# Self-attention softmax spread over an extra slot: tile step schedule, exponentials in two halves, and the slot numbers on all engines

A Trainium2 kernel in raw Bass, reviewed for correctness before it was run.

## The reference

~~~python
import numpy as np
import jax
import jax.numpy as jnp
def _softmax(x, axis=-1):
    return jax.nn.softmax(x, axis=axis)
def _gelu(x):
    return jax.nn.gelu(x, approximate=True)
def _silu(x):
    return jax.nn.silu(x)
def _sigmoid(x):
    return jax.nn.sigmoid(x)
def _layernorm(x, axis=-1, eps=1e-05):
    m = jnp.mean(x, axis=axis, keepdims=True)
    v = jnp.var(x, axis=axis, keepdims=True)
    return (x - m) / jnp.sqrt(v + eps)
def _scatter_add(tgt, idx, src, axis=0):
    return tgt.at[idx].add(src)
def _segment_sum(src, seg, n):
    return jax.ops.segment_sum(src, seg, n)
kernel_name = 'mk_perceiver_d1_seqx_r2_e246e9'
def setup_inputs(seed: int=0):
    np.random.seed(seed)
    _w = jnp.asarray
    def _rec_inputs():
        import jax
        import jax.numpy as jnp
        _rk = jax.random.key(seed)
        x = 7.22e-05 + 1 * jax.random.normal(jax.random.fold_in(_rk, 1), (8, 64, 512), jnp.float32)
        _lenS = 64 - jax.random.randint(jax.random.fold_in(_rk, 7), (8,), 0, max(1, 64 // 4) + 1, jnp.int32)
        _lenS2 = 1601 - jax.random.randint(jax.random.fold_in(_rk, 8), (8,), 0, max(1, 1601 // 4) + 1, jnp.int32)
        _ctx_1024P = jax.random.normal(jax.random.fold_in(_rk, 11), (8, 16, 512), jnp.float32)
        _ctx_1024c = jax.random.dirichlet(jax.random.fold_in(_rk, 511), 0.3 * jnp.ones((16,), jnp.float32), (8, 1601))
        _ctx_1024t = jnp.einsum('bsk,bkd->bsd', _ctx_1024c, _ctx_1024P)
        _ctx_1024t = _ctx_1024t * jax.lax.rsqrt(jnp.mean(jnp.square(_ctx_1024t)) + 1e-12) * 0.953939
        ctx_1024 = 4.13588e-05 + 0.999923 * (_ctx_1024t + 0.3 * jax.random.normal(jax.random.fold_in(_rk, 611), (8, 1601, 512), jnp.float32))
        return (x, ctx_1024)
    x, ctx_1024 = _rec_inputs()
    def _L0_xattn_setup():
        import jax, jax.numpy as jnp
        import numpy as np
        B, SQ, SKV, E, H = (4, 1024, 1024, 512, 16)
        HD = E // H
        def stablemax(x):
            s = jnp.where(x >= 0, x + 1.0, 1.0 / (1.0 - x))
            return s / jnp.sum(s, axis=-1, keepdims=True)
        key = jax.random.key(seed)
        ks = jax.random.split(key, 6)
        scale = 1.0 / np.sqrt(E)
        return {'query': jax.random.normal(ks[0], (B, SQ, E), jnp.float32), 'key_value': jax.random.normal(ks[1], (B, SKV, E), jnp.float32), 'Wq': jax.random.normal(ks[2], (E, E), jnp.float32) * scale, 'bq': jnp.zeros((E,), jnp.float32), 'Wk': jax.random.normal(ks[3], (E, E), jnp.float32) * scale, 'bk': jnp.zeros((E,), jnp.float32), 'Wv': jax.random.normal(ks[4], (E, E), jnp.float32) * scale, 'bv': jnp.zeros((E,), jnp.float32), 'Wo': jax.random.normal(ks[5], (E, E), jnp.float32) * scale, 'bo': jnp.zeros((E,), jnp.float32)}
    _L0_xattn_all = _L0_xattn_setup()
    _L0_xattn_in = {k: v for k, v in _L0_xattn_all.items() if k in ('Wq', 'bq', 'Wk', 'bk', 'Wv', 'bv', 'Wo', 'bo')}
    del _L0_xattn_all
    def _L0_attn_setup():
        import jax, jax.numpy as jnp
        import numpy as np
        B, T, C = (4, 1024, 512)
        NQ, D = (8, C // 8)
        key = jax.random.key(seed)
        ks = jax.random.split(key, 6)
        s = 0.02
        return {'x': jax.random.normal(ks[0], (B, T, C), dtype=jnp.float32), 'Wk': jax.random.normal(ks[1], (C, D), dtype=jnp.float32) * s, 'Wv': jax.random.normal(ks[2], (C, D), dtype=jnp.float32) * s, 'Wq': jax.random.normal(ks[3], (NQ, C, D), dtype=jnp.float32) * s, 'Wp': jax.random.normal(ks[4], (NQ * D, C), dtype=jnp.float32) * s, 'bp': jnp.zeros((C,), dtype=jnp.float32)}
    _L0_attn_all = _L0_attn_setup()
    _L0_attn_in = {k: v for k, v in _L0_attn_all.items() if k in ('Wk', 'Wv', 'Wq', 'Wp', 'bp')}
    del _L0_attn_all
    def _L0_ffn_setup():
        import jax, jax.numpy as jnp
        import numpy as np
        D_MODEL = 512
        HIDDEN = 2048
        NUM_EXPERTS = 8
        TOP_K = 2
        NUM_SHARED = 2
        def _gelu(x):
            return jax.nn.gelu(x, approximate=False)
        key = jax.random.key(seed)
        ks = jax.random.split(key, 12)
        s = 0.02
        return {'x': jax.random.normal(ks[0], (2, 1024, D_MODEL), dtype=jnp.float32), 'rW': jax.random.normal(ks[1], (D_MODEL, NUM_EXPERTS), dtype=jnp.float32) * s, 'rb': jnp.zeros((NUM_EXPERTS,), dtype=jnp.float32), 'W1': jax.random.normal(ks[2], (NUM_EXPERTS, D_MODEL, HIDDEN), dtype=jnp.float32) * s, 'b1': jnp.zeros((NUM_EXPERTS, HIDDEN), dtype=jnp.float32), 'W2': jax.random.normal(ks[3], (NUM_EXPERTS, HIDDEN, D_MODEL), dtype=jnp.float32) * s, 'b2': jnp.zeros((NUM_EXPERTS, D_MODEL), dtype=jnp.float32), 'sW1': jax.random.normal(ks[4], (NUM_SHARED, D_MODEL, HIDDEN), dtype=jnp.float32) * s, 'sb1': jnp.zeros((NUM_SHARED, HIDDEN), dtype=jnp.float32), 'sW2': jax.random.normal(ks[5], (NUM_SHARED, HIDDEN, D_MODEL), dtype=jnp.float32) * s, 'sb2': jnp.zeros((NUM_SHARED, D_MODEL), dtype=jnp.float32)}
    _L0_ffn_all = _L0_ffn_setup()
    _L0_ffn_in = {k: v for k, v in _L0_ffn_all.items() if k in ('rW', 'rb', 'W1', 'b1', 'W2', 'b2', 'sW1', 'sb1', 'sW2', 'sb2')}
    del _L0_ffn_all
    return {'x': x, 'ctx_1024': ctx_1024, 'L0_xattn_Wq': _L0_xattn_in['Wq'], 'L0_xattn_bq': _L0_xattn_in['bq'], 'L0_xattn_Wk': _L0_xattn_in['Wk'], 'L0_xattn_bk': _L0_xattn_in['bk'], 'L0_xattn_Wv': _L0_xattn_in['Wv'], 'L0_xattn_bv': _L0_xattn_in['bv'], 'L0_xattn_Wo': _L0_xattn_in['Wo'], 'L0_xattn_bo': _L0_xattn_in['bo'], 'L0_attn_Wk': _L0_attn_in['Wk'], 'L0_attn_Wv': _L0_attn_in['Wv'], 'L0_attn_Wq': _L0_attn_in['Wq'], 'L0_attn_Wp': _L0_attn_in['Wp'], 'L0_attn_bp': _L0_attn_in['bp'], 'L0_ffn_rW': _L0_ffn_in['rW'], 'L0_ffn_rb': _L0_ffn_in['rb'], 'L0_ffn_W1': _L0_ffn_in['W1'], 'L0_ffn_b1': _L0_ffn_in['b1'], 'L0_ffn_W2': _L0_ffn_in['W2'], 'L0_ffn_b2': _L0_ffn_in['b2'], 'L0_ffn_sW1': _L0_ffn_in['sW1'], 'L0_ffn_sb1': _L0_ffn_in['sb1'], 'L0_ffn_sW2': _L0_ffn_in['sW2'], 'L0_ffn_sb2': _L0_ffn_in['sb2']}
def reference(x, ctx_1024, L0_xattn_Wq, L0_xattn_bq, L0_xattn_Wk, L0_xattn_bk, L0_xattn_Wv, L0_xattn_bv, L0_xattn_Wo, L0_xattn_bo, L0_attn_Wk, L0_attn_Wv, L0_attn_Wq, L0_attn_Wp, L0_attn_bp, L0_ffn_rW, L0_ffn_rb, L0_ffn_W1, L0_ffn_b1, L0_ffn_W2, L0_ffn_b2, L0_ffn_sW1, L0_ffn_sb1, L0_ffn_sW2, L0_ffn_sb2):
    import jax
    import jax.numpy as jnp
    def _L0_xattn_ref(query, key_value, Wq, bq, Wk, bk, Wv, bv, Wo, bo):
        import jax, jax.numpy as jnp
        import numpy as np
        B, SQ, SKV, E, H = (4, 1024, 1024, 512, 16)
        HD = E // H
        def stablemax(x):
            s = jnp.where(x >= 0, x + 1.0, 1.0 / (1.0 - x))
            return s / jnp.sum(s, axis=-1, keepdims=True)
        b = query.shape[0]
        q = query @ Wq.T + bq
        k = key_value @ Wk.T + bk
        v = key_value @ Wv.T + bv
        q = q.reshape(b, -1, H, HD).transpose(0, 2, 1, 3)
        k = k.reshape(b, -1, H, HD).transpose(0, 2, 1, 3)
        v = v.reshape(b, -1, H, HD).transpose(0, 2, 1, 3)
        scores = jnp.einsum('bhqd,bhkd->bhqk', q, k) / np.sqrt(HD).astype(np.float32)
        attn = stablemax(scores)
        context = jnp.einsum('bhqk,bhkd->bhqd', attn, v)
        context = context.transpose(0, 2, 1, 3).reshape(b, -1, E)
        return context @ Wo.T + bo
    def _L0_attn_ref(x, Wk, Wv, Wq, Wp, bp):
        import jax, jax.numpy as jnp
        import numpy as np
        B, T, C = (4, 1024, 512)
        NQ, D = (8, C // 8)
        b, t, c = x.shape
        scale = c ** (-0.5)
        k = x @ Wk
        v = x @ Wv
        q = jnp.einsum('btc,qcd->bqtd', x, Wq)
        wei = jnp.einsum('bqtd,bsd->bqts', q, k) * scale
        causal = jnp.tril(jnp.ones((t, t), dtype=bool))
        wei = jnp.where(causal, wei, -jnp.inf)
        wei = jax.nn.softmax(wei, axis=-1)
        out = jnp.einsum('bqts,bsd->btqd', wei, v)
        out = out.reshape(b, t, -1)
        return out @ Wp + bp
    def _L0_ffn_ref(x, rW, rb, W1, b1, W2, b2, sW1, sb1, sW2, sb2):
        import jax, jax.numpy as jnp
        import numpy as np
        D_MODEL = 512
        HIDDEN = 2048
        NUM_EXPERTS = 8
        TOP_K = 2
        NUM_SHARED = 2
        def _gelu(x):
            return jax.nn.gelu(x, approximate=False)
        B, L, D = x.shape
        xf = x.reshape(-1, D)
        sh = _gelu(jnp.einsum('td,sdh->sth', xf, sW1) + sb1[:, None, :])
        shared = jnp.einsum('sth,shd->std', sh, sW2) + sb2[:, None, :]
        shared = shared.mean(axis=0)
        gates = xf @ rW + rb
        topk_vals, topk_idx = jax.lax.top_k(gates, TOP_K)
        topk_probs = jax.nn.softmax(topk_vals, axis=-1)
        onehot = topk_idx[:, :, None] == jnp.arange(NUM_EXPERTS)[None, None, :]
        w = jnp.sum(topk_probs[:, :, None] * onehot, axis=1)
        h = _gelu(jnp.einsum('td,edh->eth', xf, W1) + b1[:, None, :])
        y = jnp.einsum('eth,ehd->etd', h, W2) + b2[:, None, :]
        moe = jnp.einsum('te,etd->td', w, y)
        return (shared + moe).reshape(B, L, D)
    x = x + _L0_xattn_ref(_layernorm(x, axis=-1), ctx_1024, L0_xattn_Wq, L0_xattn_bq, L0_xattn_Wk, L0_xattn_bk, L0_xattn_Wv, L0_xattn_bv, L0_xattn_Wo, L0_xattn_bo)
    x = x + _L0_attn_ref(_layernorm(x, axis=-1), L0_attn_Wk, L0_attn_Wv, L0_attn_Wq, L0_attn_Wp, L0_attn_bp)
    x = x + _L0_ffn_ref(_layernorm(x, axis=-1), L0_ffn_rW, L0_ffn_rb, L0_ffn_W1, L0_ffn_b1, L0_ffn_W2, L0_ffn_b2, L0_ffn_sW1, L0_ffn_sb1, L0_ffn_sW2, L0_ffn_sb2)
    return x
_drawn_inputs = setup_inputs
def setup_inputs(seed=0):
    import zlib
    import numpy as np
    out = dict(_drawn_inputs(seed))
    spreads = {'L0_xattn_bq': (0.0, 0.457),
     'L0_xattn_bk': (0.0, 2.0),
     'L0_xattn_bv': (0.0, 0.1),
     'L0_xattn_bo': (0.0, 0.1),
     'L0_attn_bp': (0.0, 0.1),
     'L0_ffn_rb': (0.0, 0.1),
     'L0_ffn_b1': (0.0, 0.1),
     'L0_ffn_b2': (0.0, 0.1),
     'L0_ffn_sb1': (0.0, 0.1),
     'L0_ffn_sb2': (0.0, 0.1)}
    factors = {'L0_attn_Wk': 8.0, 'L0_attn_Wq': 8.0}
    for name, (base, spread) in spreads.items():
        noise = np.random.default_rng([zlib.crc32(name.encode()), seed]).standard_normal(out[name].shape)
        drawn = base * np.exp(spread * noise) if base else spread * noise
        out[name] = jnp.asarray(drawn.astype(out[name].dtype))
    for name, factor in factors.items():
        out[name] = (out[name] * factor).astype(out[name].dtype)
    return out
~~~

## The kernel before

This version passed the check below.

Parts that the change does not touch are left out, as marked.

~~~python
from contextlib import ExitStack
import concourse.bass as bass
from concourse import mybir
F32 = mybir.dt.float32
F32R = mybir.dt.float32r
BF16 = mybir.dt.bfloat16
U32 = mybir.dt.uint32
I32 = mybir.dt.int32
ALU = mybir.AluOpType
ACT = mybir.ActivationFunctionType
AX = mybir.AxisListType
P = 128
D = 512
NB = 8
NQ = 64
SKV = 1601
PARTS = [(0, 256), (256, 256), (512, 256), (768, 256), (1024, 256), (1280, 321)]
NPT = len(PARTS)
WID = 322
EPS = 1e-5
XSCALE = float(32) ** -0.5
ASCALE = float(512) ** -0.5
NE = 8
HID = 2048
NPART = NPT * NB
PER = 13
NCH = PER * NB
VR = 4
NR = 9
NBLK = 15
STEPS = ((0, (("w",),)), (2, (("turn",),)), (3, (("q",),)), (4, (("kv",),)), (5, (("sc",),)), (7, (("pt",),)),
         (8, (("o", 0), ("o", 1))), (9, (("pr",),)))
NSLOT = NCH + 13
def first(i):
    return PER * (i // NPT) + 2 * (i % NPT)
def chunks_of(i):
    return 3 if i % NPT == NPT - 1 else 2
def width(i):
    return PARTS[i % NPT][1]
def chunk(n):
    b, r = divmod(n, PER)
    q = min(r // 2, NPT - 1)
    k = r - 2 * q
    return b * NPT + q, k, min(P, PARTS[q][1] - k * P)
def key_groups(slot):
    early, late = [], []
    for i in range(1, NPART):
        f = first(i - 1)
        if chunks_of(i - 1) == 2:
            early += [(i, 0)] * (slot == f) + [(i, 2)] * (slot == f + 1)
            late += [(i, 1)] * (slot == f) + [(i, 3)] * (slot == f + 1)
        else:
            early += [(i, 0)] * (slot == f) + [(i, 2)] * (slot == f + 1) + [(i, 3)] * (slot == f + 2)
            late += [(i, 1)] * (slot == f)
    return early, late
def ending(slot, lag):
    b, r = divmod(slot - (PER - 1) - lag, PER)
    return b if r == 0 and 0 <= b < NB else None
def tile(slot, d):
    t, r = divmod(slot - (2 * PER + 3) - d, 2 * PER)
    return t if r == 0 and 0 <= t < 4 else None
def norm(l, t):
    return t if l == 0 else 4 + 2 * t + l - 1
def projections():
    uses = [("k", 0, g) for g in range(4)] + [("v", 0), ("v", 1)]
    for n in range(NSLOT):
        early, late = key_groups(n)
        for d, what in STEPS:
            if tile(n, d) is not None:
                uses += [w[:1] + (tile(n, d),) + w[1:] for w in what]
        uses += [("k", i, g) for i, g in early]
        b = ending(n, 2)
        if b is not None:
            uses.append(("d", b))
        uses += [("k", i, g) for i, g in late]
        if n + 2 < NCH:
            uses.append(("v", n + 2))
    return uses
def build(nc, x, ctx0, ctx1, ctx2, ctx3, ctx4, ctx5, wq, bq, wk, bk, wv, bv, wo, bo, ak, av, aq, ap_, abp, rw, rb,
# ... lines 80 to 82 left out
    with st:
        def sb(name, shape, dt=F32):
            return st.enter_context(nc.sbuf_tensor(name, shape, dt))
        bank = [st.enter_context(nc.psum_tensor(f"bank{i}", [P, 512], F32)) for i in range(4)]
        po = st.enter_context(nc.psum_tensor("po", [P, 2048], F32))
# ... lines 88 to 121 left out
        V2 = sb("V2", [P, P])
        mx = sb("mx", [P, 8])
        rs = sb("rs", [P, 8])
        Q2 = oT = xa
        pT = xaT[:, :, :].rearrange("p c k -> p (c k)")
        smv = sm[:].rearrange("p (a s) -> p a s", s=64)
        hr = (sm, xa)
        wT = pT[0:10, :]
        b1r = K2[:, :, :].rearrange("p a k -> p (a k)")[:, 0:16 * NBLK].rearrange("p (k j) -> p k j", j=16)
        part1 = ExitStack()
        def sb1(name, shape, dt=F32):
            return part1.enter_context(nc.sbuf_tensor(name, shape, dt))
# ... lines 134 to 163 left out
        G = sb("G", [P, 2, 4, P], BF16)
# ... lines 165 to 167 left out
        GT = sb("GT", [P, 2, 4, P], F32R)
# ... lines 169 to 171 left out
        tif = sb("tif", [P, 4, 8])
        pr = sb("pr", [P, 4, 4])
        wts = sb("wts", [P, 4, 10])
        oh = sb("oh", [P, 2, 4, 8])
# ... lines 176 to 189 left out
        def sb3(name, shape, dt=F32):
            return part3.enter_context(nc.sbuf_tensor(name, shape, dt))
# ... lines 192 to 201 left out
        GA = xT[:, 0, :].rearrange("p (t k) -> p t k", t=4)
        GB = xT[:, 1, :].rearrange("p (t k) -> p t k", t=4)
# ... lines 204 to 209 left out
        names = (
# ... lines 211 to 213 left out
            "wkh_act wvh_act ch_act kh_act t_act vh_act ln_act ex_act qh_act out_act rstd_act xt_act q_act "
            "exp_act xh_act gap_act wT_act ge_act wh_act gw_act rg_act yh_act "
            "pad_dve eps_dve iota_dve idb_dve wkl_dve wvl_dve cl_dve bqs_dve xr_dve proj_read f_dve sh_dve sl_dve "
            "ql_dve out_dve cr_dve bn_dve xn_dve xa_dve xt_dve sm_dve nrm_dve xl_dve rt_dve hd_dve "
            "wl_dve xg_dve wc_dve y_dve rh_dve yl_dve sum_dve "
            "const_pool mask_pool iota_pool qz_pool sel_pool cl_pool da_pool k2_pool bp_pool wl_pool xb_pool"
        ).split()
        s = {n: st.enter_context(nc.semaphore(n)) for n in names}
        ring_in = [st.enter_context(nc.semaphore(f"ring{i}_in")) for i in range(NR)]
        b1_in = [st.enter_context(nc.semaphore(f"b1_{k}_in")) for k in range(NBLK)]
# ... lines 224 to 251 left out
        def gathered_rows(h, l, lo):
            j, e_ = divmod(h, 2)
            r0 = 64 * j + 32 * (1 - e_ if lo else e_)
            a = po[r0:r0 + 32, 1024 * e_:1024 * e_ + 1024].rearrange("p (g c) -> p g c", g=4)
            return a[:, :, 128 * j + 64 * l:128 * j + 64 * l + 64]
        def ctx_views(i):
            n, u = width(i), i % 2
            return (ctxt[:, u, 0:4 * n].rearrange("p (c k) -> p c k", c=4), cxh[:, u, :, 0:n], cxl[:, u, :, 0:n])
        def sync(e):
            def load_ctx(i):
                n = width(i)
                e.dma_start(ctxt[:, i % 2, 0:4 * n], ctxs[i % NPT][i // NPT]).then_inc(s[f"ctx{i % 2}_in"], 16)
            e.dma_start(wkt, wk).then_inc(s["wk_in"], 16)
            load_ctx(0)
            e.dma_start(bkt[:], bk).then_inc(s["bk_in"], 16)
            e.dma_start(xres[:], x).then_inc(s["x_in"], 16)
            e.dma_start(wvt[:], wv).then_inc(s["wv_in"], 16)
            e.dma_start(wqt[:], wq).then_inc(s["wq_in"], 16)
            load_ctx(1)
            for dst, src in ((bqt[:], bq), (bvt[:], bv), (bot[:], bo), (bpt[:], abp), (rbt[:], rb), (rwt[:], rw),
                             (b1s[:, 0, :], b1[8]), (b1s[:, 1, :], b1[9]), (b2t[:], b2), (akt[:], ak), (avt[:], av)):
                e.dma_start(dst, src).then_inc(s["small_in"], 16)
            e.wait_ge(s["cl_dve"], 1)
            load_ctx(2)
            e.wait_ge(s["cl_pool"], 1)
            load_ctx(3)
            e.wait_ge(s["q_pe"], 4)
            e.dma_start(wot[:], wo).then_inc(s["wo_in"], 16)
            for n in range(NCH):
                for i in range(4, NPART):
                    if first(i - 3) - 2 == n:
                        e.wait_ge(s["cl_pool"], i - 2)
                        load_ctx(i)
                if n < NCH - PER:
                    t = tile(n, 0)
                    if t is not None:
                        e.wait_ge(s["wo_pe"], t + 1)
                        e.dma_start(wqt[:], aq).then_inc(s["aq_in"], 16)
                    t = tile(n, 3)
                    if t is not None:
                        e.wait_ge(s["q2_pe"], t + 1)
                        e.dma_start(wqt[:], ap_).then_inc(s["ap_in"], 16)
                    t = tile(n, 9)
                    if t is not None:
                        e.wait_ge(s["pr_pe"], t + 1)
                        e.dma_start(wot[:], wo).then_inc(s["wo_in"], 16)
            def load_shared(n):
                e_, r = divmod(n, 8)
                q, kind = divmod(r, 2)
                e.dma_start(ring[:, slot(n), :], (w1, w2)[kind][8 + e_, q]).then_inc(ring_in[slot(n)], 16)
            def wait_slot(n):
                m = n - NR
                if m < 3:
                    e.wait_ge(s["wl_pool"], m + 1)
                elif m < 16:
                    e.wait_ge(s["wl_dve"], m - 2)
                else:
                    k, r = divmod(m - 16, 8)
                    kind, q = divmod(r, 4)
                    if kind == 0:
                        e.wait_ge(s["ru_pe"], 4 * k + q + 1)
                    else:
                        e.wait_ge(s["wl_dve"], 16 + 4 * k + q - 2)
            e.wait_ge(s["k_pe"], 4 * NPART)
            e.wait_ge(s["v_pe"], NCH)
            e.dma_start(aqt, aq).then_inc(ring_in[0], 16)
            e.dma_start(apt, ap_).then_inc(ring_in[1], 16)
            for n in range(5):
                load_shared(n)
            e.wait_ge(s["s_pe"], 2 * NCH)
            for n in range(5, 7):
                load_shared(n)
            e.wait_ge(s["q2_pe"], 4)
            load_shared(7)
            e.wait_ge(s["pr_pe"], 4)
            load_shared(8)
            for n in range(9, 16):
                wait_slot(n)
                load_shared(n)
            e.wait_ge(s["rt_dve"], RT_INT)
            blocks = e.value_load(kint[0:1, 15:16], min_val=0, max_val=NBLK)
            def load_block(k):
                ex = e.value_load(kint[0:1, k:k + 1], min_val=0, max_val=7)
                e.dma_start(b1r[:, k, :], b1[ex]).then_inc(b1_in[k], 16)
                for kind in (0, 1):
# ... lines 337 to 349 left out
        def pool(e):
# ... lines 351 to 405 left out
            context_lo(1)
            for n in range(NCH):
                for i in range(2, NPART):
                    if first(i - 1) - 2 == n:
# ... lines 410 to 431 left out
        def pe(e):
# ... lines 433 to 507 left out
            def output(t):
# ... lines 509 to 513 left out
                m.then_inc(s["wo_pe"], 1)
            def turn(l, t, dst):
                e.wait_ge(s["xn_dve"], 2 * l + t + 1)
                for c in range(4):
# ... lines 518 to 524 left out
            def turn_rows(t):
                dst = take("turn", t)
                e.wait_ge(s["xa_dve"], t + 1)
                for c in range(4):
                    m = e.transpose(dst[:, c * P:(c + 1) * P], xa[:, c * P:(c + 1) * P], ident[:])
                m.then_inc(s["xa_pe"], 1)
            def self_queries(t):
                dst, w = take("q", t), wqt if t < 3 else aqt
                e.wait_ge(s["proj_read"], use["turn", t] + 1)
                if t < 3:
                    e.wait_ge(s["aq_in"], 16 * (t + 1))
# ... lines 536 to 542 left out
            def self_keys(t):
                dst = take("kv", t)
                if t == 0:
                    e.wait_ge(s["small_in"], 176)
# ... lines 547 to 551 left out
            def self_scores(t):
                dst = take("sc", t)[:].rearrange("p (r m b s) -> p r m b s", r=2, m=2, b=2)
                e.wait_ge(s["proj_read"], use["kv", t] + 1)
                for b in range(2):
                    for mp in range(2):
# ... lines 557 to 559 left out
                m.then_inc(s["s2_pe"], 1)
            def turn_attention(t):
                dst = take("pt", t)
                e.wait_ge(s["nrm_dve"], 2 * t + 2)
                for hp in range(4):
                    m = e.transpose(dst[:, P * hp:P * hp + P], sm[:, P * hp:P * hp + P], ident[:])
                m.then_inc(s["pt_pe"], 1)
            def attended(t):
                for b in range(2):
                    dst = take("o", t, b)
                    r = slice(64 * b, 64 * b + 64)
                    e.wait_ge(s["proj_read"], use["pt", t] + 1)
                    e.matmul(dst[:], V2[r, :], pT[r, :], start=True, stop=True).then_inc(s["o_pe"], 1)
            def self_output(t):
                dst, w = take("pr", t), wqt if t < 3 else apt
                e.wait_ge(s["proj_read"], use["o", t, 1] + 1)
                if t < 3:
                    e.wait_ge(s["ap_in"], 16 * (t + 1))
                else:
                    e.wait_ge(ring_in[1], 16)
                for hp in range(4):
                    m = e.matmul(dst[:], oT[:, P * hp:P * hp + P], w[:, hp, :], start=(hp == 0), stop=(hp == 3))
                m.then_inc(s["pr_pe"], 1)
            e.wait_ge(s["idb_dve"], 1)
            warm(30, bank[7])
            for g in range(4):
                keys(0, g)
            for n in range(2):
                values(n)
            for t in range(4):
                turn(0, t, bank[2 + t])
            e.wait_ge(s["wq_in"], 16)
            e.wait_ge(s["xt_act"], 2)
            e.wait_ge(s["xt_dve"], 2)
            for g in range(4):
                dst = bank[(6, 7, 2, 3)[g]]
                for c in range(4):
                    m = e.matmul(dst[:], wqt[:, c, g * P:(g + 1) * P], xT[:, c, :], start=(c == 0), stop=(c == 3))
                m.then_inc(s["q_pe"], 1)
            for n in range(NSLOT):
                early, late = key_groups(n)
                if n == NCH + 3:
                    e.wait_ge(s["f_dve"], 2 * NCH)
                    warm(40, bank[2])
                elif n > NCH + 4:
                    e.wait_ge(s["out_dve"], 8 * NB)
                    warm(16, bank[7])
                if tile(n, 0) is not None:
                    output(tile(n, 0))
                if tile(n, 2) is not None:
                    turn_rows(tile(n, 2))
                if tile(n, 3) is not None:
                    self_queries(tile(n, 3))
                if tile(n, 4) is not None:
                    self_keys(tile(n, 4))
                if tile(n, 5) is not None:
                    self_scores(tile(n, 5))
                if tile(n, 7) is not None:
                    turn_attention(tile(n, 7))
                if tile(n, 8) is not None:
                    attended(tile(n, 8))
                if tile(n, 9) is not None:
                    self_output(tile(n, 9))
                if n == NCH + 3:
                    e.wait_ge(s["out_dve"], 8 * NB)
                    for t in range(3):
                        turn(2, t, bank[2 + t])
                if n == NCH + 9:
                    e.wait_ge(s["xt_act"], 5)
                    for t in range(3):
                        gate(t)
                if n < NCH:
                    scores(n)
                for i, g in early:
                    keys(i, g)
                if ending(n, 2) is not None:
                    denominators(ending(n, 2))
                if 1 <= n < NCH + 1 and (n - 1) % PER:
                    weighted(n - 1)
                for i, g in late:
                    keys(i, g)
                if n + 2 < NCH:
                    values(n + 2)
                if 1 <= n < NCH + 1 and (n - 1) % PER == 0:
                    weighted(n - 1)
            turn(2, 3, bank[3])
            e.wait_ge(s["xt_act"], 6)
            gate(3).then_inc(s["gate_pe"], 1)
            def shared_up(n):
                e_, j = divmod(n, 16)
                q, jj = divmod(j, 4)
                un = unit_shared(e_, q, 0)
                if jj == 0:
                    e.wait_ge(s["wl_pool"] if un < 3 else s["wl_dve"], un + 1 if un < 3 else un - 2)
                if n >= 2:
                    e.wait_ge(s["ge_act"], n - 1)
                elif n == 0:
                    e.wait_ge(s["xl_dve"], 4)
                k_ = 0
                for c in range(4):
                    for w_, x_ in ((wsh, xTh), (wsh, xTl), (wsl, xTh)):
                        m = e.matmul(bank[n % 2][:], w_[:, un % 3, 512 * c + 128 * jj:512 * c + 128 * jj + 128],
                                     x_[:, c, :], start=(k_ == 0), stop=(k_ == 11))
                        k_ += 1
                m.then_inc(s["hu_pe"], 1)
# ... lines 665 to 790 left out
        def act(e):
# ... lines 792 to 800 left out
            def keys_hi(i, g):
# ... lines 802 to 807 left out
                e.activation(kh[:, u, g, 0:n], pj[use["k", i, g] % 2][:, 0:n], ACT.Identity,
                             bias=bkt[:, g:g + 1]).then_inc(s["kh_act"], 1)
            def values_hi(n):
                kn = chunk(n)[2]
# ... lines 812 to 815 left out
            def queries_hi(b, h):
# ... lines 817 to 822 left out
                e.copy(qbh[r, b % 2, :, 64 * h:64 * h + 64], qc[r, :, 64 * b:64 * b + 64]).then_inc(s["qh_act"], 1)
            def root(l, t):
                e.wait_ge(s["bn_dve"], 2 * norm(l, t) + 2)
                e.activation(sd[:, t:t + 1], mv[:, t, 1:2], ACT.Ln, bias=epsb[:, 0:1]).then_inc(s["rstd_act"], 1)
                e.wait_ge(s["rstd_act"], 2 * norm(l, t) + 1)
                e.activation(rstd[:, t:t + 1], sd[:, t:t + 1], ACT.Exp, scale=-0.5).then_inc(s["rstd_act"], 1)
            def turned(l, t, src):
                e.wait_ge(s["xt_pe"], 2 * l + t + 1)
# ... lines 831 to 847 left out
            for t in range(4):
                root(0, t)
            keys_hi(0, 0)
            keys_hi(0, 1)
# ... lines 852 to 862 left out
            for g in range(4):
                e.wait_ge(s["q_pe"], g + 1)
                e.activation(qc[:, g, :], bank[(6, 7, 2, 3)[g]][:], ACT.Identity, bias=bqs[:, g:g + 1],
                             scale=XSCALE).then_inc(s["q_act"], 1)
            for h in range(4):
                queries_hi(0, h)
            for n in range(NSLOT):
                early, late = key_groups(n)
                if 1 <= n < NCH - 1:
                    values_hi(n + 1)
                if n < NCH:
                    w, kn = n % 2, chunk(n)[2]
                    if n >= 2:
                        e.wait_ge(s["da_pool"], n - 1)
                    for hb in range(2):
                        e.wait_ge(s["s_pe"], 2 * n + hb + 1)
                        e.activation(tt[0:kn, w, 512 * hb:512 * hb + 512], scb[hb][0:kn, :], ACT.Relu,
                                     scale=-1.0).then_inc(s["t_act"], 1)
                    e.wait_ge(s["t_act"], 2 * n + 2)
                    e.activation(tt[0:kn, w, :], tt[0:kn, w, :], ACT.Ln, bias=1.0).then_inc(s["ln_act"], 1)
                for i, g in early:
                    keys_hi(i, g)
                if n < NCH:
                    e.wait_ge(s["ln_act"], n + 1)
                    e.activation(tt[0:kn, w, :], tt[0:kn, w, :], ACT.Exp, scale=-1.0).then_inc(s["ex_act"], 1)
                for i, g in late:
                    keys_hi(i, g)
                if ending(n, 1) is not None:
                    batch_low(ending(n, 1))
                for i in range(2, NPART):
                    if first(i - 1) - 2 == n:
                        context_hi(i)
                b, h = divmod(n + 5, PER)
                if 0 < b < NB and h < 4:
                    queries_hi(b, h)
                if tile(n, 0) is not None:
                    root(1, tile(n, 0))
                if n == NCH + 3:
                    e.wait_ge(s["wo_pe"], 4)
                    for t in range(3):
                        turned(2, t, bank[2 + t])
                        split_hi(t)
                t = tile(n, 5)
                if t is not None:
                    e.wait_ge(s["sm_dve"], 2 * t + 2)
                    for a in range(8):
                        m = e.activation(smv[:, a, :], smv[:, a, :], ACT.Exp, bias=mx[:, a:a + 1],
                                         accum_out=rs[:, a:a + 1])
                    m.then_inc(s["exp_act"], 1)
                if tile(n, 9) is not None:
                    root(2, tile(n, 9))
            for m in range(3):
                e.wait_ge(ring_in[slot(m)], ring_value(m))
                e.copy(wsh[:, m, :], ring[:, slot(m), :]).then_inc(s["wh_act"], 1)
            turned(2, 3, bank[3])
            split_hi(3)
            e.wait_ge(s["rt_dve"], RT_DIFF)
            e.activation(pr[:, :, 1], pr[:, :, 0], ACT.Exp).then_inc(s["gap_act"], 1)
            def weights_hi(m):
                un = unit_split(m)
                e.wait_ge(ring_in[slot(un)], ring_value(un))
                wait_weights(e, m)
                e.copy(wsh[:, m % 3, :], ring[:, slot(un), :]).then_inc(s["wh_act"], 1)
            for n in range(35):
                if n < 32:
                    e.wait_ge(s["hu_pe"], n + 1)
                    if n >= 2:
                        e.wait_ge(s["hd_dve"], 2 * (n - 2) + 2)
                    e_, j = divmod(n, 16)
                    e.activation(hr[n % 2][:], bank[n % 2][:], ACT.Gelu,
                                 bias=b1s[:, e_, j:j + 1]).then_inc(s["ge_act"], 1)
                if n == 3:
                    e.wait_ge(s["wt_pe"], 1)
                    e.copy(wT, bank[3][0:10, :]).then_inc(s["wT_act"], 1)
                if n == 6:
                    e.wait_ge(s["gt_pe"], 1)
                    e.copy(GT[:, 0, :, :], bank[3][:].rearrange("p (c k) -> p c k", c=4)).then_inc(s["gw_act"], 1)
                for m in splits_at(n):
                    weights_hi(m)
            e.wait_ge(s["y_pe"], 4)
            e.wait_ge(s["y_dve"], 4)
            e.wait_ge(s["rt_dve"], RT_INT)
            blocks = e.value_load(kint[0:1, 15:16], min_val=0, max_val=NBLK)
            def routed(k):
                y = k % 2
                for q in range(4):
                    if q < 3:
                        weights_hi(16 + 4 * k + q)
                    n = 4 * k + q
                    e.wait_ge(s["ru_pe"], n + 1)
                    if n >= 2:
                        e.wait_ge(s["rh_dve"], 2 * (n - 2) + 2)
                    if q == 0:
                        e.wait_ge(b1_in[k], 16)
                    for jj in range(4):
                        j = 4 * q + jj
                        m = e.activation(hg[:, q % 2, P * jj:P * jj + P], bank[q % 2][:, P * jj:P * jj + P], ACT.Gelu,
                                         bias=b1r[:, k, j:j + 1])
                    m.then_inc(s["rg_act"], 1)
                weights_hi(16 + 4 * k + 3)
# ... lines 963 to 992 left out
        def vector(e):
# ... lines 994 to 1022 left out
                e.wait_ge(s["sh_dve"], n + 1)
                e.tensor_tensor(s_part(n, kn, 1), t_read(n, kn), s_part(n, kn, 0).bitcast(F32),
                                ALU.subtract).then_inc(s["sl_dve"], 1)
            def stats_of(l, t):
                e.bn_stats(stats[:, t, :], xres[:, t, :]).then_inc(s["bn_dve"], 1)
                e.wait_ge(s["bn_dve"], 2 * norm(l, t) + 1)
                e.bn_aggr(mv[:, t, :], stats[:, t, :]).then_inc(s["bn_dve"], 1)
            def rows(l, t):
                e.wait_ge(s["rstd_act"], 2 * norm(l, t) + 2)
                e.tensor_scalar(xa[:] if l == 1 else xn[:, t, :], xres[:, t, :], mv[:, t, 0:1], rstd[:, t:t + 1],
                                ALU.subtract, ALU.mult).then_inc(s["xa_dve" if l == 1 else "xn_dve"], 1)
            def turned(l, t, src):
                e.wait_ge(s["xt_pe"], 2 * l + t + 1)
                e.tensor_copy(xT[:, :, t * P:(t + 1) * P],
                              src[:].rearrange("p (c k) -> p c k", c=4)).then_inc(s["xt_dve"], 1)
            def rows_turned(t):
                e.wait_ge(s["xa_pe"], t + 1)
                e.tensor_copy(pT, pj[use["turn", t] % 2][:]).then_inc(s["proj_read"], 1)
            def self_queries(t):
                e.wait_ge(s["q2_pe"], t + 1)
                e.tensor_copy(Q2[:].rearrange("p (b h t) -> p b h t", b=2, h=4),
                              pj[use["q", t] % 2][:].rearrange("p (h b t) -> p b h t", b=2, h=4)).then_inc(s["proj_read"], 1)
            def self_keys(t):
                src = pj[use["kv", t] % 2]
                e.wait_ge(s["kv_pe"], t + 1)
                if t == 0:
                    e.wait_ge(s["k2_pool"], 1)
                for j in range(2):
                    e.tensor_copy(K2[64 * j:64 * j + 64, j, :], src[64 * j:64 * j + 64, 0:P])
                e.tensor_copy(V2[:], src[:, P:2 * P]).then_inc(s["proj_read"], 1)
            def masked(t):
                if t == 0:
                    e.wait_ge(s["mask_pool"], 3)
                e.wait_ge(s["s2_pe"], t + 1)
                e.scalar_tensor_tensor(smv, pj[use["sc", t] % 2][:].rearrange("p (a s) -> p a s", s=64), ASCALE,
                                       mask[:].unsqueeze(1).to_broadcast([P, 8, 64]), ALU.mult,
                                       ALU.add).then_inc(s["proj_read"], 1)
                e.wait_ge(s["proj_read"], use["sc", t] + 1)
                e.tensor_reduce(mx[:], smv, AX.X, ALU.max).then_inc(s["sm_dve"], 1)
                e.wait_ge(s["sm_dve"], 2 * t + 1)
                e.tensor_scalar(mx[:], mx[:], -1.0, None, ALU.mult).then_inc(s["sm_dve"], 1)
            def softmax(t):
                e.wait_ge(s["exp_act"], t + 1)
                e.reciprocal(rs[:], rs[:]).then_inc(s["nrm_dve"], 1)
                e.wait_ge(s["nrm_dve"], 2 * t + 1)
                e.tensor_tensor(smv, smv, rs[:].unsqueeze(2).to_broadcast([P, 8, 64]), ALU.mult).then_inc(s["nrm_dve"], 1)
            def attention_turned(t):
                e.wait_ge(s["pt_pe"], t + 1)
                e.tensor_copy(pT, pj[use["pt", t] % 2][:]).then_inc(s["proj_read"], 1)
            def attended(t):
                ov = oT[:].rearrange("p (h b t) -> p h b t", h=4, b=2)
                for b in range(2):
                    e.wait_ge(s["o_pe"], 2 * t + b + 1)
                    src = pj[use["o", t, b] % 2][:].rearrange("p (h x t) -> p h x t", h=4, x=2)
                    for x_ in range(2):
                        q = slice(64 * x_, 64 * x_ + 64)
                        m = e.tensor_copy(ov[q, :, b, :], src[q, :, x_, :])
                    m.then_inc(s["proj_read"], 1)
            def self_output(t):
                e.wait_ge(s["pr_pe"], t + 1)
                e.wait_ge(s["bp_pool"], t + 1)
                e.tensor_tensor(xres[:, t, :], pj[use["pr", t] % 2][:], xres[:, t, :],
                                ALU.add).then_inc(s["proj_read"], 1)
            def split_lo(t):
                e.wait_ge(s["xh_act"], t + 1)
                c = slice(t * P, (t + 1) * P)
                e.tensor_tensor(xTl[:, :, c], xT[:, :, c], xTh[:, :, c].bitcast(F32), ALU.subtract).then_inc(s["xl_dve"], 1)
            def batch_out(b):
                y = b % 2
                if b >= 2:
                    e.wait_ge(s["cr_dve"], 12 * (b - 2) + 12)
                for h in range(4):
                    r = slice(32 * h, 32 * h + 32)
                    e.wait_ge(s["out_act"], 4 * b + h + 1)
                    e.tensor_tensor(cU[r, y, :, :], gathered_rows(h, 0, False), lows[r, :, :],
                                    ALU.add).then_inc(s["out_dve"], 1)
                for h in range(4):
                    r = slice(32 * h, 32 * h + 32)
                    e.wait_ge(s["out_dve"], 8 * b + h + 1)
                    e.tensor_tensor(cU[r, y, :, :], gathered_rows(h, 1, False), cU[r, y, :, :],
                                    ALU.add).then_inc(s["out_dve"], 1)
            def denominators(b):
                e.wait_ge(s["d_pe"], b + 1)
                if b:
                    e.wait_ge(s["cr_dve"], 12 * b)
# ... lines 1108 to 1147 left out
            rows(0, 3)
            keys_lo(0, 0)
            keys_lo(0, 1)
            e.wait_ge(s["wvh_act"], 1)
            e.tensor_tensor(wvl[:], wvt[:], wvh[:].bitcast(F32), ALU.subtract).then_inc(s["wvl_dve"], 1)
            keys_lo(0, 2)
            keys_lo(0, 3)
            values_lo(0)
            values_lo(1)
            turned(0, 1, bank[3])
            turned(0, 3, bank[5])
            e.wait_ge(s["small_in"], 176)
            e.tensor_scalar(bqs[:], bqt[:], XSCALE, None, ALU.mult).then_inc(s["bqs_dve"], 1)
            for t in range(4):
                e.tensor_tensor(xres[:, t, :], xres[:, t, :], bot[:], ALU.add).then_inc(s["xr_dve"], 1)
            for h in range(4):
                queries_lo(0, h)
            for n in range(NSLOT):
                early, late = key_groups(n)
                if 1 <= n < NCH - 1:
                    values_lo(n + 1)
                t = tile(n, 0)
                if t is not None:
                    if t == 3:
                        e.wait_ge(s["d_pe"], NB)
                        for t_ in range(3):
                            rows(2, t_)
                    if t == 0:
                        e.wait_ge(s["xr_dve"], 4)
                    output(t)
                    e.wait_ge(s["proj_read"], use["w", t] + 1)
                    stats_of(1, t)
                if tile(n, 1) is not None:
                    rows(1, tile(n, 1))
                if tile(n, 2) is not None:
                    rows_turned(tile(n, 2))
                if tile(n, 3) is not None:
                    self_queries(tile(n, 3))
                if tile(n, 4) is not None:
                    self_keys(tile(n, 4))
                if tile(n, 5) is not None:
                    masked(tile(n, 5))
                if tile(n, 6) is not None:
                    softmax(tile(n, 6))
                if tile(n, 7) is not None:
                    attention_turned(tile(n, 7))
                if tile(n, 8) is not None:
                    attended(tile(n, 8))
                t = tile(n, 9)
                if t is not None:
                    self_output(t)
                    e.wait_ge(s["proj_read"], use["pr", t] + 1)
                    stats_of(2, t)
                if n in (NCH + 5, NCH + 7, NCH + 9):
                    split_lo((n - NCH - 5) // 2)
                for i, g in early:
                    keys_lo(i, g)
                if ending(n, 2) is not None:
                    denominators(ending(n, 2))
                if n < NCH:
                    weights(n, 0)
                    weights(n, 1)
                for i, g in late:
                    keys_lo(i, g)
                if ending(n, 1) is not None:
                    batch_out(ending(n, 1))
                for lag in (2, 3):
                    if ending(n, lag) is not None:
                        for g in (2 * lag - 4, 2 * lag - 3):
                            normalised(ending(n, lag), g)
                if n < NCH:
                    weights_hi(n)
                    weights_lo(n)
                b, h = divmod(n + 5, PER)
                if 0 < b < NB and h < 4:
                    queries_lo(b, h)
            rows(2, 3)
            split_lo(3)
            count = [0]
            def step(instruction):
                instruction.then_inc(s["rt_dve"], 1)
                count[0] += 1
                e.wait_ge(s["rt_dve"], count[0])
            e.wait_ge(s["gate_pe"], 1)
            step(e.tensor_tensor(gates[:], bank[2][:, 0:32].rearrange("p (t e) -> p t e", t=4),
                                 rbt[:].unsqueeze(1).to_broadcast([P, 4, 8]), ALU.add))
            for t in range(4):
                step(e.max(top[:, t, :], gates[:, t, :]))
            for t in range(4):
                step(e.max_index(tidx[:, t, :], top[:, t, :], gates[:, t, :]))
            step(e.tensor_tensor(pr[:, :, 0], top[:, :, 1], top[:, :, 0], ALU.subtract))
            step(e.tensor_copy(tif[:], tidx[:]))
            for n_ in range(2):
# ... lines 1241 to 1243 left out
            e.wait_ge(s["gap_act"], 1)
            step(e.tensor_scalar(pr[:, :, 2], pr[:, :, 1], 1.0, None, ALU.add))
            step(e.reciprocal(pr[:, :, 2], pr[:, :, 2]))
            step(e.tensor_tensor(pr[:, :, 3], pr[:, :, 2], pr[:, :, 1], ALU.mult))
            for n_ in range(2):
                step(e.tensor_tensor(ohw[:, n_, :, :], oh[:, n_, :, :],
                                     pr[:, :, 2 + n_:3 + n_].to_broadcast([P, 4, 8]), ALU.mult))
            step(e.memset(wts[:], 0.5))
            step(e.tensor_tensor(wts[:, :, 0:8], ohw[:, 0, :, :], ohw[:, 1, :, :], ALU.add))
# ... lines 1253 to 1275 left out
            def build_G(k):
# ... lines 1277 to 1286 left out
                step(e.scalar_tensor_tensor(b_, gsk[:, y, :, :], 128.0, a_, ALU.is_lt, ALU.mult))
                step(e.tensor_tensor(a_, b_, pr[:, :, 2:4].rearrange("p t n -> p n t"), ALU.mult))
                step(e.tensor_tensor(c_, wk_[:, 0, 0, :], wk_[:, 0, 1, :], ALU.add))
                step(e.tensor_copy(wb[:, y, :, 0], c_))
# ... lines 1291 to 1371 left out
def kernel(**inputs):
# ... lines 1373 to 1408 left out
    args = {k: nc.dram_tensor("in_" + k, v.shape, mybir.dt.from_np(v.dtype), kind="ExternalInput").ap()
            for k, v in arrays.items()}
    o = nc.dram_tensor("out_0", (4, P, D), F32, kind="ExternalOutput").ap()
# ... lines 1412 to 1415 left out
~~~

## The change

The eight exponentials of a self-attention tile sit in one slot on the scalar engine and hold up the cross-attention work of that slot. The change issues four of them in step 5 and four in step 6. Everything after them moves one slot later: normalisation to 7, attention transpose to 8, the value product to 9, the output projection to 10. `STEPS`, `NSLOT`, the per-engine slot tests and the `exp_act` count are changed to match.

~~~diff
--- before.py
+++ after.py
@@ -27,11 +27,11 @@
 NCH = PER * NB
 VR = 4
 NR = 9
 NBLK = 15
-STEPS = ((0, (("w",),)), (2, (("turn",),)), (3, (("q",),)), (4, (("kv",),)), (5, (("sc",),)), (7, (("pt",),)),
-         (8, (("o", 0), ("o", 1))), (9, (("pr",),)))
-NSLOT = NCH + 13
+STEPS = ((0, (("w",),)), (2, (("turn",),)), (3, (("q",),)), (4, (("kv",),)), (5, (("sc",),)), (8, (("pt",),)),
+         (9, (("o", 0), ("o", 1))), (10, (("pr",),)))
+NSLOT = NCH + 14
 def first(i):
     return PER * (i // NPT) + 2 * (i % NPT)
 def chunks_of(i):
     return 3 if i % NPT == NPT - 1 else 2
@@ -290,9 +290,9 @@
                     t = tile(n, 3)
                     if t is not None:
                         e.wait_ge(s["q2_pe"], t + 1)
                         e.dma_start(wqt[:], ap_).then_inc(s["ap_in"], 16)
-                    t = tile(n, 9)
+                    t = tile(n, 10)
                     if t is not None:
                         e.wait_ge(s["pr_pe"], t + 1)
                         e.dma_start(wot[:], wo).then_inc(s["wo_in"], 16)
             def load_shared(n):
@@ -613,14 +613,14 @@
                 if tile(n, 4) is not None:
                     self_keys(tile(n, 4))
                 if tile(n, 5) is not None:
                     self_scores(tile(n, 5))
-                if tile(n, 7) is not None:
-                    turn_attention(tile(n, 7))
                 if tile(n, 8) is not None:
-                    attended(tile(n, 8))
+                    turn_attention(tile(n, 8))
                 if tile(n, 9) is not None:
-                    self_output(tile(n, 9))
+                    attended(tile(n, 9))
+                if tile(n, 10) is not None:
+                    self_output(tile(n, 10))
                 if n == NCH + 3:
                     e.wait_ge(s["out_dve"], 8 * NB)
                     for t in range(3):
                         turn(2, t, bank[2 + t])
@@ -901,17 +901,18 @@
                     e.wait_ge(s["wo_pe"], 4)
                     for t in range(3):
                         turned(2, t, bank[2 + t])
                         split_hi(t)
-                t = tile(n, 5)
-                if t is not None:
-                    e.wait_ge(s["sm_dve"], 2 * t + 2)
-                    for a in range(8):
-                        m = e.activation(smv[:, a, :], smv[:, a, :], ACT.Exp, bias=mx[:, a:a + 1],
-                                         accum_out=rs[:, a:a + 1])
-                    m.then_inc(s["exp_act"], 1)
-                if tile(n, 9) is not None:
-                    root(2, tile(n, 9))
+                for half in range(2):
+                    t = tile(n, 5 + half)
+                    if t is not None:
+                        e.wait_ge(s["sm_dve"], 2 * t + 2)
+                        for a in range(4 * half, 4 * half + 4):
+                            m = e.activation(smv[:, a, :], smv[:, a, :], ACT.Exp, bias=mx[:, a:a + 1],
+                                             accum_out=rs[:, a:a + 1])
+                        m.then_inc(s["exp_act"], 1)
+                if tile(n, 10) is not None:
+                    root(2, tile(n, 10))
             for m in range(3):
                 e.wait_ge(ring_in[slot(m)], ring_value(m))
                 e.copy(wsh[:, m, :], ring[:, slot(m), :]).then_inc(s["wh_act"], 1)
             turned(2, 3, bank[3])
@@ -1061,9 +1062,9 @@
                 e.tensor_reduce(mx[:], smv, AX.X, ALU.max).then_inc(s["sm_dve"], 1)
                 e.wait_ge(s["sm_dve"], 2 * t + 1)
                 e.tensor_scalar(mx[:], mx[:], -1.0, None, ALU.mult).then_inc(s["sm_dve"], 1)
             def softmax(t):
-                e.wait_ge(s["exp_act"], t + 1)
+                e.wait_ge(s["exp_act"], 2 * t + 2)
                 e.reciprocal(rs[:], rs[:]).then_inc(s["nrm_dve"], 1)
                 e.wait_ge(s["nrm_dve"], 2 * t + 1)
                 e.tensor_tensor(smv, smv, rs[:].unsqueeze(2).to_broadcast([P, 8, 64]), ALU.mult).then_inc(s["nrm_dve"], 1)
             def attention_turned(t):
@@ -1186,15 +1187,15 @@
                 if tile(n, 4) is not None:
                     self_keys(tile(n, 4))
                 if tile(n, 5) is not None:
                     masked(tile(n, 5))
-                if tile(n, 6) is not None:
-                    softmax(tile(n, 6))
                 if tile(n, 7) is not None:
-                    attention_turned(tile(n, 7))
+                    softmax(tile(n, 7))
                 if tile(n, 8) is not None:
-                    attended(tile(n, 8))
-                t = tile(n, 9)
+                    attention_turned(tile(n, 8))
+                if tile(n, 9) is not None:
+                    attended(tile(n, 9))
+                t = tile(n, 10)
                 if t is not None:
                     self_output(t)
                     e.wait_ge(s["proj_read"], use["pr", t] + 1)
                     stats_of(2, t)
~~~

## The check

The check is the build for the chip, then a run in the instruction-level simulator with its race detector on. The run must end, and the outputs must be finite and agree with the reference within bounds. The ways it can end:

A. it passes
B. a data race: two accesses to the same memory (SBUF, PSUM or DRAM) that nothing orders, a PSUM bank conflict among them
C. a semaphore race: a wait that different increments can meet, or an increment or clear that is not ordered with a wait and can change what the wait sees
D. deadlock or hang: instructions wait on each other for ever, whether the build finds the cycle, the simulator stops, or the run times out
E. NaN or inf turns up in an output or on the way
F. wrong values: finite, but they differ from the reference by more than the check allows
G. a read of memory that was never written or still holds another tile's data, or an access out of bounds
H. the build refuses the kernel: no space, an operand or instruction that the hardware rules do not allow, or a check of the builder such as low-precision accumulation
I. the chip stops the program with an error

## The review, before the run

**Slot arithmetic.** `tile(slot, d)` fires at slot 29 + 26t + d. With `PER = 13` and `NCH = 104`, tiles start at slots 29, 55, 81 and 107. Tile 3's last step is now 107 + 10 = 117, and `NSLOT = NCH + 14` = 118 covers it on PE, ACT and DVE.

**Exponentials.** Half 0 runs at `tile(n, 5)` and half 1 at `tile(n, 6)`, on columns 0–3 and 4–7. Each half waits for `sm_dve` at 2t+2 and adds one to `exp_act`, so the count after tile t is 2t+2. `softmax` waits for exactly that. All eight columns of `rs` are written before the reciprocal. `mx` and `sm` are next rewritten by `masked(t+1)`, which follows `softmax(t)` and `attention_turned(t)` on DVE. Safe.

**Projection banks.** At most one step of one tile falls in any slot, because the steps span 10 and tiles are 26 apart. The order from `projections()` therefore still matches PE and DVE program order, and `STEPS` carries the new 8, 9, 10. Safe.

**xa / pT reuse.** `oT` is written at step 9 and read at step 10. The next `rows(1, t+1)` comes after DVE has waited for `pr_pe`. `pT` is rewritten at step 8, after `kv_pe`. Safe.

**Norm order.** `root(2, t)` moves to step 10 with `stats_of(2, t)`, before `root(1, t+1)`, so the `bn_dve` and `rstd_act` counts keep their order. After the loop, `rows(2, 3)` waits for `rstd_act` at 24, which slot 117 supplies.

**Extra slot.** At n = 117 PE runs one more `warm(16, bank[7])` behind `out_dve` = 64. Harmless.

**Weight reloads on the sync queue.** This is the place that deserves the least trust. The three reloads sit under `if n < NCH - PER:`, that is n < 91, and the change leaves this bound alone. The `wo` reload is now keyed on `t = tile(n, 10)`.

- Tile 0: n = 39, issued.
- Tile 1: n = 65, issued.
- Tile 2: n = 81 + 10 = 91, and 91 < 91 is false, so it is not issued.

Before the change the step was 9, so tile 2 gave n = 90 and just passed the bound. The other two reloads for tile 2 fall at n = 81 and 84 and still pass.

`wo_in` now receives the initial load and two reloads, 3 × 16 = 48. It used to receive 64. No later `dma_start(wot[:], wo)` appears in the sync code shown.

`output(3)` at slot 107 needs the fourth copy. The first `wo` load waits for `q_pe`, and the `aq` load into `wqt` waits for `wo_pe`, so `wot` and `wqt` appear to share storage. That storage holds `ap_` after tile 2.

The body of `output` is left out. The earlier version passed the race detector with a DMA as producer, and the `aq` and `ap_` loads shown are each waited for on their own completion semaphores. `output(3)` therefore most likely waits for `wo_in` at 64, in the same form as `aq_in` at `16 * (t + 1)`.

PE then stops at slot 107 for ever:

- `wo_pe` never reaches 4, so ACT stops at `e.wait_ge(s["wo_pe"], 4)` in slot `NCH + 3`.
- DVE stops in `output(3)`.
- `q2_pe` never reaches 4, so sync stops before `load_shared(7)`.

No other queue can supply the missing 16. If the wait were somehow weaker, the result would be wrong values from `ap_` weights. Nothing earlier in tiles 0–2 looks able to fail first.

Chances: A 3%, B 2%, C 1%, D 90%, E 0.5%, F 2.5%, G 0.5%, H 0.3%, I 0.2%.

Forecast: D

## The result

The version deadlocked.

~~~text
DeadlockException: Deadlock detected!
simulate(): machine quiescent with 35 timeline(s) still parked — deadlock:
  core 0 I-13311: parked on SemWait { wait: SyncWait { sync_type: semaphore, id: 117, ant_name: Some("wo_pe"), wait_mode: sem_ge_imm, wait_value: Some(4), wait_reg: None }, receive_overhead_ns: 7 }
  core 0 I-13313: parked on DeviceAcquire { device: Engine { engine: DVE, component: WAIT_STAGE }, role: OTHER, parts: DeviceParts { mask: 65535, mode: 0 } }
  core 0 I-13315: parked on DeviceAcquire { device: Engine { engine: DVE, component: WAIT_STAGE }, role: OTHER, parts: DeviceParts { mask: 65535, mode: 0 } }
  core 0 I-13317: parked on DeviceAcquire { device: Engine { engine: DVE, component: WAIT_STAGE }, role: OTHER, parts: DeviceParts { mask: 65535, mode: 0 } }
  core 0 I-13319: parked on DeviceAcquire { device: Engine { engine: DVE, component: WAIT_STAGE }, role: OTHER, parts: DeviceParts { mask: 65535, mode: 0 } }
  core 0 I-13321: parked on DeviceAcquire { device: Engine { engine: DVE, component: WAIT_STAGE }, role: OTHER, parts: DeviceParts { mask: 65535, mode: 0 } }
  core 0 I-13323: parked on DeviceAcquire { device: Engine { engine: DVE, component: WAIT_STAGE }, role: OTHER, parts: DeviceParts { mask: 65535, mode: 0 } }
  core 0 I-13325: parked on DeviceAcquire { device: Engine { engine: DVE, component: WAIT_STAGE }, role: OTHER, parts: DeviceParts { mask: 65535, mode: 0 } }
  core 0 I-13326: parked on DeviceAcquire { device: Engine { engine: DVE, component: WAIT_STAGE }, role: OTHER, parts: DeviceParts { mask: 65535, mode: 0 } }
  core 0 I-13333: parked on DeviceAcquire { device: Engine { engine: DVE, component: ISSUE_QUEUE }, role: OTHER, parts: DeviceParts { mask: 65535, mode: 0 } }
  core 0 I-16627: parked on SemWait { wait: SyncWait { sync_type: semaphore, id: 178, ant_name: Some("bn_dve"), wait_mode: sem_ge_imm, wait_value: Some(22), wait_reg: None }, receive_overhead_ns: 8 }
  core 0 I-16629: parked on DeviceAcquire { device: Engine { engine: Activation, component: WAIT_STAGE }, role: OTHER, parts: DeviceParts { mask: 65535, mode: 0 } }
  core 0 I-16631: parked on DeviceAcquire { device: Engine { engine: Activation, component: WAIT_STAGE }, role: OTHER, parts: DeviceParts { mask: 65535, mode: 0 } }
  core 0 I-17959: parked on SemWait { wait: SyncWait { sync_type: semaphore, id: 117, ant_name: Some("wo_pe"), wait_mode: sem_ge_imm, wait_value: Some(4), wait_reg: None }, receive_overhead_ns: 8 }
  core 0 I-18150: parked on SemWait { wait: SyncWait { sync_type
~~~

## The repair

A later version passed the same check. Against the failing version:

~~~diff
--- before.py
+++ after.py
@@ -276,31 +276,30 @@
             e.wait_ge(s["cl_pool"], 1)
             load_ctx(3)
             e.wait_ge(s["q_pe"], 4)
             e.dma_start(wot[:], wo).then_inc(s["wo_in"], 16)
             for n in range(NCH):
                 for i in range(4, NPART):
                     if first(i - 3) - 2 == n:
                         e.wait_ge(s["cl_pool"], i - 2)
                         load_ctx(i)
-                if n < NCH - PER:
-                    t = tile(n, 0)
-                    if t is not None:
-                        e.wait_ge(s["wo_pe"], t + 1)
-                        e.dma_start(wqt[:], aq).then_inc(s["aq_in"], 16)
-                    t = tile(n, 3)
-                    if t is not None:
-                        e.wait_ge(s["q2_pe"], t + 1)
-                        e.dma_start(wqt[:], ap_).then_inc(s["ap_in"], 16)
-                    t = tile(n, 10)
-                    if t is not None:
-                        e.wait_ge(s["pr_pe"], t + 1)
-                        e.dma_start(wot[:], wo).then_inc(s["wo_in"], 16)
+                t = tile(n, 0)
+                if t is not None:
+                    e.wait_ge(s["wo_pe"], t + 1)
+                    e.dma_start(wqt[:], aq).then_inc(s["aq_in"], 16)
+                t = tile(n, 3)
+                if t is not None:
+                    e.wait_ge(s["q2_pe"], t + 1)
+                    e.dma_start(wqt[:], ap_).then_inc(s["ap_in"], 16)
+                t = tile(n, 10)
+                if t is not None:
+                    e.wait_ge(s["pr_pe"], t + 1)
+                    e.dma_start(wot[:], wo).then_inc(s["wo_in"], 16)
             def load_shared(n):
                 e_, r = divmod(n, 8)
                 q, kind = divmod(r, 2)
                 e.dma_start(ring[:, slot(n), :], (w1, w2)[kind][8 + e_, q]).then_inc(ring_in[slot(n)], 16)
             def wait_slot(n):
                 m = n - NR
                 if m < 3:
                     e.wait_ge(s["wl_pool"], m + 1)
                 elif m < 16:
~~~

## Why

**The fault.** The change moves the output projection to step 10, so the reload of `wot` on the sync queue is keyed on `t = tile(n, 10)`. The reload still sits under `if n < NCH - PER:`, which the change leaves alone. That bound is 104 − 13 = 91.

`tile(n, d)` fires at slot 29 + 26t + d. The three tests under the guard give these slots:

- `tile(n, 0)`: 29, 55 and 81 for tiles 0 to 2.
- `tile(n, 3)`: 32, 58 and 84.
- `tile(n, 10)`: 39, 65 and 91.

Slot 91 is not below 91, so the third reload is never issued. With the old step 9 it fell at slot 90 and passed by one. `wo_in` now gets the first load and two reloads, 48 in all, where the earlier version gave it 64.

**How the message comes about.** On the tensor engine, tile 3's `output(3)` is called in slot 107, and `m.then_inc(s["wo_pe"], 1)` is its last act. The wait inside `output` is left out of the listing. It must need more than 48 on `wo_in`, in all likelihood 64, because the repair adds that increment and the hang goes.

- The vector engine reaches `output(t)` with t = 3 in its slot 107. It is parked on `wo_pe` at 4, so it never reaches `stats_of(1, t)`, which comes after.
- The scalar engine, in its slot 107, calls `root(1, tile(n, 0))` before the block under `if n == NCH + 3:`. `norm(1, 3)` is 10, so that call waits for `bn_dve` at 2·10 + 2 = 22. The vector engine has made 20 increments: 8 for the first norm and 12 for tiles 0 to 2. The message shows `bn_dve` parked with `wait_value: Some(22)`, with Activation instructions held behind the wait stage.
- The sync queue is not holding the reload back. It has gone past `n == 91` without emitting it. By code order its next wait that cannot be met is `e.wait_ge(s["q2_pe"], 4)`, since tile 3's queries come on the tensor engine in slot 110, after the stop.

At the root this is a missing increment. The engines downstream wait on each other only because the tensor engine never gets its 16.

**The repair.** It drops the guard, so the three tests run over all of `range(NCH)`. Tile 3's slots would be 107, 110 and 117, all outside 0 to 103, so no extra load appears. The `aq` and `ap_` loads were already issued for all three tiles, and un-indenting them changes nothing. The one new action is at n = 91: `e.wait_ge(s["pr_pe"], t + 1)` with t = 2, then `e.dma_start(wot[:], wo).then_inc(s["wo_in"], 16)`. That restores both the fourth copy of the weights and the count of 64. The version with only this difference passed, so it is a cure, and the moved steps, halved exponentials and new `exp_act` count were not at fault.

**Not settled.** The printed message breaks off before any line on `wo_in`, so the tensor engine's own wait is inferred. The engine behind the second `wo_pe` line, I-17959, is not named. That `wot` and `wqt` share storage is likewise inferred from the reload pattern.

## On a chip

The fault would hang a chip too: the code never issues the load that raises `wo_in` the last 16, so the program cannot end. This rests on the code, on the inferred wait in `output`, and on the Trainium skill's page "Debugging Trainium Hangs", which names an unsatisfiable set of semaphore waits as a cause of a kernel hang and `NRT_TIMEOUT` as a status for a run that outlives its limit.

## The review in hindsight

The review was right, and one step decided it: "Tile 2: n = 81 + 10 = 91, and 91 < 91 is false, so it is not issued." It then counted `wo_in` at 48 against the 64 of the passing version. For the hidden body of `output` it inferred a wait on `wo_in` at 64, in the same form as `aq_in`.

One detail of the stop was wrong. The review said "ACT stops at `e.wait_ge(s["wo_pe"], 4)` in slot `NCH + 3`". In that slot `root(1, tile(n, 0))` stands first and waits for `bn_dve` at 22, which the stopped vector engine cannot supply. The tool shows that wait. Reading the scalar engine's loop from top to bottom would have given it; the forecast does not depend on it.

## What to carry to other kernels

When a step of a slot schedule moves later, work out its last slot for every trip and compare it with every bound around it, loop ends and guards alike. A guard written as a round expression such as `NCH - PER` may have had no slot to spare. Then add up each DMA semaphore's increments over all trips and set the total against the largest wait. When an engine stops, read its code from the top of the slot to find the first wait that cannot be met.
